# A change to a kernel

A Trainium2 kernel in raw Bass. Each change is traced through the code before it is run; then its result is given, and at the end why.

## The inputs

The reference program's inputs, by name, type and shape:

~~~text
x: float32 [8, 64, 512]
ctx_1024: float32 [8, 1601, 512]
mask_SxS2_ik0: int32 [64, 1601]
L0_xattn_Wq: float32 [512, 512]
L0_xattn_Wk: float32 [512, 512]
L0_xattn_Wv: float32 [512, 512]
L0_xattn_gru_wih: float32 [1536, 512]
L0_xattn_gru_whh: float32 [1536, 512]
L0_xattn_gru_bih: float32 [1536]
L0_xattn_gru_bhh: float32 [1536]
L0_xattn_slot_norm_w: float32 [512]
L0_xattn_input_norm_w: float32 [512]
L0_attn_ln_w: float32 [512]
L0_attn_ln_b: float32 [512]
L0_attn_A_log: float32 [512, 16]
L0_attn_B_mat: float32 [512, 16]
L0_attn_C_mat: float32 [512, 16]
L0_attn_D_vec: float32 [512]
L0_attn_out_w: float32 [512, 512]
L0_attn_out_b: float32 [512]
L0_attn_ln2_w: float32 [512]
L0_attn_ln2_b: float32 [512]
L0_attn_ffn1_w: float32 [2048, 512]
L0_attn_ffn1_b: float32 [2048]
L0_attn_ffn2_w: float32 [512, 2048]
L0_attn_ffn2_b: float32 [512]
L0_ffn_conv_w: float32 [512, 512, 3]
L0_ffn_conv_b: float32 [512]
L0_ffn_wqkv: float32 [1536, 512]
L0_ffn_bqkv: float32 [1536]
L0_ffn_wo: float32 [512, 512]
L0_ffn_bo: float32 [512]
L0_ffn_ln1_g: float32 [512]
L0_ffn_ln1_b: float32 [512]
L0_ffn_gate_w: float32 [512, 8]
L0_ffn_gate_b: float32 [8]
L0_ffn_w1: float32 [8, 512, 2048]
L0_ffn_b1: float32 [8, 2048]
L0_ffn_w2: float32 [8, 2048, 512]
L0_ffn_b2: float32 [8, 512]
L0_ffn_ln2_g: float32 [512]
L0_ffn_ln2_b: float32 [512]
L1_xattn_Wq: float32 [512, 512]
L1_xattn_bq: float32 [512]
L1_xattn_Wk: float32 [512, 512]
L1_xattn_bk: float32 [512]
L1_xattn_Wv: float32 [512, 512]
L1_xattn_bv: float32 [512]
L1_xattn_Wo: float32 [512, 512]
L1_xattn_bo: float32 [512]
L1_attn_Wq: float32 [512, 512]
L1_attn_bq: float32 [512]
L1_attn_Wk: float32 [512, 512]
L1_attn_bk: float32 [512]
L1_attn_Wv: float32 [512, 512]
L1_attn_bv: float32 [512]
L1_attn_Wo: float32 [512, 512]
L1_attn_bo: float32 [512]
L1_ffn_router_w: float32 [512, 8]
L1_ffn_w1: float32 [8, 512, 2048]
L1_ffn_w2: float32 [8, 2048, 512]
~~~

## The kernel

This version passes the check below. Parts that the changes do not touch are left out, as marked.

~~~python
import numpy as np
import concourse.bass as bass
from concourse import mybir
from contextlib import ExitStack, contextmanager
FP32, BF16, I32 = mybir.dt.float32, mybir.dt.bfloat16, mybir.dt.int32
FP32R = mybir.dt.float32r
ALU, ACT, AX = mybir.AluOpType, mybir.ActivationFunctionType, mybir.AxisListType
B, S, D = 8, 64, 512
T = B * S
P = 128
KC = D // P
M = 1601
MT = -(-M // P)
# ... lines 14 to 16 left out
H, HD = 16, 32
G = H // KC
E_, F = 8, 2048
# ... lines 20 to 22 left out
RING = 4
MB = MP // 4
NEG = -1e30
# ... lines 26 to 38 left out
    VAT[_k] = _n
    _n += _w
NVEC = _n
ROWS = [("gate_b", 8), ("bv3", D), ("bv4", D), ("bv5", D), ("iota_slot", D), ("iota_e", 4 * E_), ("in_last", 1)]
RAT, _n = {}, 0
for _k, _w in ROWS:
# ... lines 45 to 51 stand in the diff
class Steps:
    def __init__(self, sems, own_key, marks, new):
        self.sems, self.own_key, self.marks, self.new = sems, own_key, marks, new
        self.count, self.i, self.inside = {}, None, None
    def load(self, key, name=None, by=16):
        self.count[key] = self.count.get(key, 0) + by
# ... lines 58 to 60 left out
    def step(self, name=None, by=1):
        return self.load(self.own_key, name, by)
    def same(self, name, other=None):
        self.new.at[name] = self.new.at[other] if other else (self.own_key, self.count[self.own_key], self.inside)
    def done(self, name, back=0):
        key, n, loop = self.marks.at.get(name, (self.own_key, 1, None))
        per, reps = self.marks.per.get((loop, key), (0, 1))
        if loop is None:
            return self.sems[key], n
        if loop == self.inside:
            assert n - per * back >= 0, (name, n, per)
            return self.sems[key], n - per * back + self.i * per
        return self.sems[key], n + per * (reps - 1)
    def last(self, *names, back=0):
        last = {}
        for name in names:
            key, n, _ = self.marks.at.get(name, (self.own_key, 1, None))
            if n >= last.get(key, (0, None))[0]:
                last[key] = n, name
        return [self.done(name, back) for _, name in last.values()]
    def ahead(self, name, key, loop):
        self.new.at[name] = (key, self.count[key], loop)
    def own(self):
        n = self.count.get(self.own_key, 0)
        if self.inside is not None:
            n = n + self.i * self.marks.per.get((self.inside, self.own_key), (0, 1))[0]
        return self.sems[self.own_key], n
    @contextmanager
    def loop(self, eng, name, reps):
        before = dict(self.count)
# ... lines 91 to 104 left out
def build(nc, marks, new, t, stages=(1, 2, 3, 4, 5, 6)):
    ctx = ExitStack()
    with ctx:
        address = {}
        def sb(name, shape, dt=FP32):
            address[name] = nc.sbuf_base
            return ctx.enter_context(nc.sbuf_tensor(name, shape, dt))
        def part(name, of, k=0, n=D):
            return nc.alloc_sbuf_tensor_at(name, [P, KC, n], FP32R, offset=address[of] + round(4 * k * KC * D))
        X = sb("X", [P, KC, T])
        TS = [sb(f"T{k}", [P, KC, T]) for k in range(6)]
        ring = [sb(f"ring{s}", [P, KC, D]) for s in range(RING)]
        RA, RB, RC = (sb(n, [P, MT * D]) for n in ("RA", "RB", "RC"))
        n0 = HALF[0][1]
        CT = [RA[:, 0:KC * n0 * P].rearrange("p (c m) -> p c m", c=KC),
              RA[:, KC * n0 * P:KC * MP].rearrange("p (c m) -> p c m", c=KC)]
        CN = [RB[:, 0:n0 * D].rearrange("p (m d) -> p m d", d=D),
              RB[:, n0 * D:MT * D].rearrange("p (m d) -> p m d", d=D)]
        RA4 = [RA[:, k * 2048:(k + 1) * 2048].rearrange("p (c m) -> p c m", c=KC) for k in range(3)]
# ... lines 124 to 129 stand in the diff
        gw = sb("gw", [P, 2, KC, E_])
        kconv = sb("kconv", [P, KC, S])
        RN = sb("RN", [P, B, MT])
        bsum = sb("bsum", [P, 12])
        inws = sb("inws", [P, 4])
        rstd = sb("rstd", [P, T])
        misc = sb("misc", [P, 512])
# ... lines 137 to 151 left out
        SLH, SLL = part("state_high", "RA", 2), part("state_low", "T1")
        SNH, SNL = part("update_high", "T5"), part("update_low", "PTs")
# ... lines 154 to 158 left out
        PS = ctx.enter_context(nc.psum_tensor("PS", [P, 8, 512], FP32))
# ... lines 160 to 166 left out
        def bank(k, n=512):
            return PS[:, k, 0:n]
# ... lines 169 to 185 left out
        slot, before, place = {}, {}, 0
        last = [None] * RING
# ... lines 188 to 216 left out
        bank_reader = {}
        def linear_pe(pe, at, tag, terms, banks, outs, after=(), chunks=None):
            for due in at.last(*after):
                pe.wait_ge(*due)
            for n, oc in enumerate(outs):
                k = banks[n % len(banks)]
                if bank_reader.get(k):
                    pe.wait_ge(*at.done(bank_reader[k]))
                for a, (w, x) in enumerate(terms):
                    if n == 0:
                        pe.wait_ge(*at.done(w))
                    for c in range(KC):
                        if chunks and n == 0 and a == 0:
                            pe.wait_ge(*at.done(f"{chunks}.{c}"))
                        mm = pe.matmul(bank(k), wt(w)[:, c, oc * P:(oc + 1) * P], x[:, c, :],
                                          start=(a == 0 and c == 0), stop=(a == len(terms) - 1 and c == KC - 1))
                mm.then_inc(*at.step(f"{tag}.{oc}"))
                bank_reader[k] = f"{tag}.{oc}.out"
            for w, _ in terms:
                at.same(w + ".used")
# ... lines 237 to 270 left out
        def norm_mean(pe, at, tag, x, after, k0=0):
# ... lines 272 to 281 left out
        def norm_scale(pe, at, tag, k0=0):
# ... lines 283 to 298 left out
        def norm_dve(dve, at, tag, x, y, w=None, b=None, xc=None, k0=0):
# ... lines 300 to 325 left out
        A_ = PTs[:, :, :]
# ... lines 327 to 334 left out
        GRU = [("whh0", "r", 0, True, False), ("whh2", "gh", 4, True, True), ("wih0", "r", 0, False, True),
# ... lines 336 to 350 left out
        def s1_pool(pool, at):
# ... lines 352 to 376 left out
            for it in range(3):
                L, N = f"s1.{it}", f"s1.{it + 1}"
# ... lines 379 to 407 left out
        def s1_pe(pe, at):
# ... lines 409 to 444 left out
            for it in range(3):
                L = f"s1.{it}"
                def scores(b, h):
                    m0, mt = HALF[h]
                    w = mt * S
                    if h == 0:
                        pe.wait_ge(*at.done(f"{L}.qb.{b}"))
                    for u in (0, 1):
                        pe.wait_ge(*at.done(f"{L}.ct{h}.{u}.{b}"))
                    for j in (0, 1):
                        pe.wait_ge(*at.done(bank_reader[2 * h + j]))
                        for c in range(KC):
                            for u in (0, 1):
                                mm = pe.matmul(PS[u * S:(u + 1) * S, 2 * h + j, 0:w], QP[:, c, u * S:(u + 1) * S],
                                               CT1[u][h][:, c, j * w:(j + 1) * w], start=(c == 0), stop=(c == KC - 1))
                        bank_reader[2 * h + j] = f"{L}.S{h}.{b}.out"
                    mm.then_inc(*at.step(f"{L}.S{h}.{b}"))
# ... lines 462 to 514 left out
                def recurrent(k):
                    w, tag, banks, first, last = GRU[k]
                    xh, xl, ready = (SLH, SLL, "state") if w[:3] == "whh" else (SNH, SNL, "update")
# ... lines 518 to 561 left out
        def s1_act(act, at):
# ... lines 563 to 565 left out
            def merged_out(j, kcs):
                g = GATES[j]
                for kc in kcs:
# ... lines 569 to 571 left out
                    act.activation(SPARE[j][kc], bank(MBANK[j][kc]).rearrange("p (c k) -> p c k", c=KC), ACT.Copy,
                                   scale=v("in_w", kc)).then_inc(*at.step(f"s1.m{g}.{kc}.out"))
# ... lines 574 to 579 left out
            def squares(b, h):
# ... lines 581 to 598 left out
            for it in range(3):
# ... lines 600 to 622 left out
                def exps(b, h):
                    m0, mt = HALF[h]
                    x = A_[:, m0:m0 + mt, :]
                    act.wait_ge(*at.done(f"{L}.sub{h}.{b}"))
                    act.activation(x, x, ACT.Exp).then_inc(*at.step(f"{L}.exp{h}.{b}"))
# ... lines 628 to 712 left out
            dve.tensor_tensor(kconv[:, :, 0:1], kconv[:, :, 0:1], vec[:, VAT["D"]:VAT["D"] + 4].unsqueeze(2), ALU.add).then_inc(*at.step("s2.response"))
            dve.wait_ge(*at.own())
        def s1_dve(dve, at):
# ... lines 716 to 720 left out
            def squares(b, h):
                m0, mt = HALF[h]
                dve.wait_ge(*at.done(f"s1.0.cn{h}.1.{b}"))
                for m in range(m0, m0 + mt):
                    dve.wait_ge(*at.own())
                    dve.scalar_tensor_tensor(out=unused[2], in0=cn(1, m), scalar=1.0, in1=cn(1, m), op0=ALU.mult, op1=ALU.mult,
                                             accum_out=ssq[:, 1, m:m + 1]).then_inc(*at.step())
# ... lines 728 to 741 left out
            for it in range(3):
# ... lines 743 to 764 left out
                def weights(b, h):
                    m0, mt = HALF[h]
                    x, sm = A_[:, m0:m0 + mt, :], stat[2 + h]
# ... lines 768 to 783 left out
                def normalise(b):
                    dve.wait_ge(*at.done(f"{L}.den.{b}"))
                    dve.tensor_scalar(rden, PS[:, DBANK[b], 448:449], 1e-6, None, ALU.add).then_inc(*at.step(f"{L}.rd.{b}"))
                    dve.wait_ge(*at.own())
                    dve.reciprocal(rden, rden).then_inc(*at.step())
                    dve.wait_ge(*at.own())
                    if b:
                        dve.wait_ge(*at.done(f"{L}.UT.{b - 1}"))
                    dve.tensor_scalar(UN, bank(6), rden, None, ALU.mult).then_inc(*at.step(f"{L}.un.{b}"))
# ... lines 793 to 945 left out
        def split_dve(dve, at, tag, x):
            for c in range(KC):
                dve.wait_ge(*at.done(f"{tag}.high{c}"))
                dve.tensor_tensor(XL[:, c, :], x[:, c, :], XH[:, c, :].bitcast(FP32), ALU.subtract).then_inc(*at.step(f"{tag}.split"))
# ... lines 950 to 954 left out
        def s2_pool(pool, at):
            pool.wait_ge(*at.done("s2.decay"))
            pool.tensor_tensor(pw[:, 0], abc[:, 1], abc[:, 2], ALU.mult).then_inc(*at.step())
            for j in range(1, S):
                pool.wait_ge(*at.own())
                pool.tensor_tensor(pw[:, j], pw[:, j - 1], abc[:, 0], ALU.mult).then_inc(*at.step("s2.powers"))
            first_low_pool(pool, at, FFN)
        def s2_pe(pe, at):
# ... lines 963 to 978 left out
            for due in at.last("s2.split", *(f"s2.out.{c}.out" for c in range(KC))):
                pe.wait_ge(*due)
# ... lines 981 to 983 left out
        def s2_act(act, at):
# ... lines 985 to 989 left out
            for c in CONV_PE:
                act.wait_ge(*at.done(f"s2.lags.{c}.{S // LAGS - 1}"))
                n = pe_from[c] * S
                act.activation(Y2[:, c, n:T], bank(c)[:, n:T], ACT.Silu).then_inc(*at.step())
# ... lines 994 to 1000 left out
        def s2_dve(dve, at):
# ... lines 1002 to 1006 left out
            for c, b0, b1 in dve_shares:
                dve.tensor_scalar(Y2[:, c, b0 * S:b1 * S], N2[:, c, b0 * S:b1 * S], kconv[:, c, 0:1], None, ALU.mult).then_inc(*at.step("s2.conv"))
            for j in range(1, S):
                for c, b0, b1 in dve_shares:
                    dve.wait_ge(sems["vector_done"], at.count["vector_done"] - len(dve_shares) + 1)
                    dve.scalar_tensor_tensor(out=y[:, c, b0:b1, j:S], in0=xn[:, c, b0:b1, 0:S - j], scalar=kconv[:, c, j:j + 1],
                                                 in1=y[:, c, b0:b1, j:S], op0=ALU.mult, op1=ALU.add).then_inc(*at.step("s2.conv"))
            for c in range(KC):
                dve.wait_ge(*at.done(f"s2.out.{c}"))
                dve.scalar_tensor_tensor(out=R2[:, c, :], in0=bank(c), scalar=v("out_b", c), in1=R2[:, c, :],
                                             op0=ALU.add, op1=ALU.add).then_inc(*at.step(f"s2.out.{c}.out"))
            at.same("s2.res", "s2.out.3.out")
# ... lines 1019 to 1021 left out
            for c in range(KC):
                dve.tensor_tensor(X[:, c, :], X[:, c, :], R2[:, c, :], ALU.add).then_inc(*at.step())
            expert_dve(dve, at, "s2.ffn", FFN, TS[3])
            for c in range(KC):
                dve.wait_ge(*at.done(f"s2.ffn.y{c}"))
                dve.wait_ge(*at.own())
# ... lines 1028 to 1102 stand in the diff
                for g in range(KC):
                    act.wait_ge(*at.done(f"{tag}.T{bp}.{g}"))
# ... lines 1105 to 1151 stand in the diff
                if tt == 0:
                    pe.wait_ge(*at.done(w))
                for c in range(KC):
# ... lines 1155 to 1163 stand in the diff
        X3, Q3, K3, V3, O3 = TS[1], TS[2], TS[3], TS[4], TS[0]
        def MOE(k):
            return f"s3.moe.{EXPERT[k]}"
        PB = RA[:, 0:E_ * T].rearrange("p (e t) -> p e t", e=E_)
        gl = misc[:, 64:96].rearrange("p (a e) -> p a e", e=E_)
        gm, gs = misc[:, 96:100], misc[:, 100:104]
        gT = misc[0:E_, 0:0 + 512]
        ga = RC[:, 0:32].rearrange("p (a e) -> p a e", e=E_)
        gst = RC[:, 64:128]
        def gate_pe(pe, at, tag, x, w, after):
            for due in at.last(*after):
                pe.wait_ge(*due)
# ... lines 1176 to 1183 left out
        def gate_act(act, at, tag):
            act.wait_ge(*at.done(f"{tag}.sub"))
            act.activation(ga, ga, ACT.Exp).then_inc(*at.step(f"{tag}.exp"))
        def gate_dve(dve, at, tag, bias):
            ps = PS[:, 0, 0:32].rearrange("p (a e) -> p a e", e=E_)
            bc = lambda a: a.unsqueeze(2).broadcast_to([P, 4, E_])
            dve.wait_ge(*at.done(f"{tag}.logits"))
            if bias:
                dve.tensor_tensor(ga, ps, row("gate_b", E_).unsqueeze(1).broadcast_to([P, 4, E_]), ALU.add).then_inc(*at.step(f"{tag}.logits.out"))
            else:
                dve.tensor_copy(ga, ps).then_inc(*at.step(f"{tag}.logits.out"))
            dve.wait_ge(*at.own())
            dve.tensor_reduce(gst[:, 0:4], ga, AX.X, ALU.max).then_inc(*at.step())
            dve.wait_ge(*at.own())
            dve.tensor_tensor(ga, ga, bc(gst[:, 0:4]), ALU.subtract).then_inc(*at.step(f"{tag}.sub"))
            dve.wait_ge(*at.done(f"{tag}.exp"))
            dve.tensor_reduce(gst[:, 4:8], ga, AX.X, ALU.add).then_inc(*at.step())
            dve.wait_ge(*at.own())
            dve.reciprocal(gst[:, 4:8], gst[:, 4:8]).then_inc(*at.step())
            dve.wait_ge(*at.own())
            dve.tensor_tensor(ga, ga, bc(gst[:, 4:8]), ALU.mult).then_inc(*at.step(f"{tag}.probs"))
        def s3_pool(pool, at):
            if 2 in stages:
# ... lines 1207 to 1213 stand in the diff
            norm_pe(pe, at, "s3.ln", X, chunk_steps("s2.ffn.y", ".out") if 2 in stages else ["x"])
            for due in at.last("s3.padded", "s3.pad"):
                pe.wait_ge(*due)
            for oc in range(KC):
                if bank_reader.get(oc):
                    pe.wait_ge(*at.done(bank_reader[oc]))
# ... lines 1220 to 1223 left out
                        mm = pe.matmul(bank(oc), wt(f"s3.conv{k}")[:, c, oc * P:(oc + 1) * P], XPAD[:, c, :, k:k + S],
                                          start=(k == 0 and c == 0), stop=(k == 2 and c == KC - 1))
                mm.then_inc(*at.step(f"s3.cv.{oc}"))
                bank_reader[oc] = f"s3.cv.{oc}.out"
            for k in range(3):
                at.same(f"s3.conv{k}.used", "s3.cv.3")
# ... lines 1230 to 1237 stand in the diff
            pe.wait_ge(*at.done("s3.g.probs"))
            for tt in range(4):
                mm = pe.transpose(PS[0:E_, 1, tt * P:(tt + 1) * P], ga[:, tt, :], C["ident"])
            mm.then_inc(*at.step("s3.gT"))
            pe.wait_ge(*at.done("s3.gT.out"))
            for x in range(E_):
# ... lines 1244 to 1246 left out
                mm = pe.matmul(bank(k), C["ident"][0:E_, x:x + 1].broadcast_to([E_, P]), gT, start=True, stop=True)
                mm.then_inc(*at.step(f"s3.pb.{x}"))
            for due in at.last("s3.pb.6.out", "s3.pb.7.out", "s3.split"):
                pe.wait_ge(*due)
# ... lines 1251 to 1255 left out
        def s3_act(act, at):
# ... lines 1257 to 1265 left out
            act.activation(gT, PS[0:E_, 1, :], ACT.Copy).then_inc(*at.step("s3.gT.out"))
# ... lines 1267 to 1269 left out
            with at.loop(act, "s3.loop", E_) as i:
                expert_act(act, at, "s3.moe", MOE, ACT.Relu, lambda k: vec[:, bass.ds(i * 16 + (VAT["b1"] + k), 1)], TS[0], True)
            norm_act(act, at, "s3.ln2", "eps5", X3)
        def s3_dve(dve, at):
            norm_dve(dve, at, "s3.ln", X, TS[0], xc=TS[0])
# ... lines 1275 to 1282 stand in the diff
                                             op0=ALU.add, op1=ALU.add).then_inc(*at.step(f"s3.o.{c}.out"))
            dve.wait_ge(*at.own())
            norm_dve(dve, at, "s3.ln1", X3, X3, w="ln1_g", b="ln1_b", xc=X3)
            gate_dve(dve, at, "s3.g", True)
            split_dve(dve, at, "s3", X3)
# ... lines 1288 to 1290 left out
            with at.loop(dve, "s3.loop", E_) as i:
                expert_dve(dve, at, "s3.moe", MOE, TS[0])
                for c in range(KC):
                    dve.wait_ge(*at.done(f"s3.moe.y{c}"))
                    dve.wait_ge(*at.own())
                    dve.scalar_tensor_tensor(out=tmp[:, c, :], in0=bank(4 + c), scalar=vec[:, bass.ds(i * 4 + (VAT["b2"] + c), 1)],
                                                 in1=PB[:, i, :], op0=ALU.add, op1=ALU.mult).then_inc(*at.step(f"s3.moe.y{c}.out"))
                    dve.wait_ge(*at.own())
                    dve.tensor_tensor(acc[:, c, :], acc[:, c, :], tmp[:, c, :], ALU.add).then_inc(*at.step())
            dve.wait_ge(*at.own())
            dve.wait_ge(*at.done("s3.moe.y3"))
            for c in range(KC):
                dve.tensor_tensor(X3[:, c, :], X3[:, c, :], acc[:, c, :], ALU.add).then_inc(*at.step(f"s3.x5.{c}"))
# ... lines 1304 to 1307 left out
            for c in range(KC):
                dve.tensor_tensor(X[:, c, :], X[:, c, :], acc[:, c, :], ALU.add).then_inc(*at.step(f"x3.{c}"))
# ... lines 1310 to 1326 left out
        SCALE = HD ** -0.5
# ... lines 1328 to 1332 left out
        def s4_pool(pool, at):
# ... lines 1334 to 1336 left out
            for b in range(B):
                N, L = f"s4.{b}", f"s4.{b - 1}"
# ... lines 1339 to 1347 left out
                pool.tensor_tensor(CL[0][:, :, :], CT[0][:, :, :], CH[0][:, :, :].bitcast(FP32), ALU.subtract).then_inc(*at.step(f"{N}.low0"))
# ... lines 1349 to 1352 left out
        def s4_pe(pe, at):
            norm_pe(pe, at, "s4.ln", X, chunk_steps("x3.") if 3 in stages else ["x"])
            linear_pe(pe, at, "s4.q", [("s4.wq", N4)], (0, 1, 2, 3), range(KC), chunks="s4.ln.done")
            for due in at.last("s4.wk.low", "s4.wv.low", *(f"s4.q.{c}.out" for c in range(KC))):
                pe.wait_ge(*due)
            (wkh, wkl), (wvh, wvl) = W4["wk"], W4["wv"]
            def keys(b, h):
                N = f"s4.{b}"
# ... lines 1361 to 1378 left out
            def vals(b, h, js):
                N = f"s4.{b}"
# ... lines 1381 to 1396 left out
            def scores(b, g, h):
                N = f"s4.{b}"
                if g == 0 and h == 0:
                    pe.wait_ge(*at.done(f"{N}.qs"))
                    pe.wait_ge(*at.done("s4.pad"))
                    pe.wait_ge(*at.done(f"{N}.K1.7.out"))
                for turn, heads in enumerate(((0, 1, 2, 3), (1, 0, 3, 2))):
                    for a in heads:
                        q, jj = a // 2, (a % 2) ^ turn
                        if not turn and a % 2 == 0 and (g or h):
                            pe.wait_ge(*at.done(f"{N}.m{g}.0.{q}" if h else f"{N}.m{g - 1}.1.{q}"))
                        r, j = slice(a * HD, (a + 1) * HD), 2 * h + jj
                        mm = pe.matmul(PS[(a % 2) * S:(a % 2 + 1) * S, 2 * q + jj, 0:MB], QS[r, g, :], KT[r, g, j * MB:(j + 1) * MB],
                                       start=True, stop=True)
                        if turn and a % 2 == 0:
                            mm.then_inc(*at.step(f"{N}.S{g}.{h}.{q}"))
            def transposes(b, g, k, q):
                N = f"s4.{b}"
# ... lines 1415 to 1426 left out
            def values(b, g, k):
                N = f"s4.{b}"
                m0, n = TG[k]
                s = (g * NG + k) * 2
                if k == 0 and (g or b):
                    pe.wait_ge(*at.done(f"{N}.o{g - 1}.out" if g else f"s4.{b - 1}.o{KC - 1}.out"))
                for due in at.last(f"{N}.t{s}.out", f"{N}.t{s + 1}.out"):
                    pe.wait_ge(*due)
                for j in range(n):
                    for q in (0, 1):
                        f = (2 * g + q) * S
                        mm = pe.matmul(PS[q * S:(q + 1) * S, 6, 0:P], VT[:, m0 + j, f:f + S], turned[(s + q) % 4][:, j, :],
                                       start=(m0 + j == 0), stop=(m0 + j == MT - 1))
                mm.then_inc(*at.step(f"{N}.v{g}.{k}"))
# ... lines 1441 to 1468 left out
            N = f"s4.{B - 1}"
# ... lines 1470 to 1479 left out
        def s4_act(act, at):
# ... lines 1481 to 1489 left out
            def keys_out(b, h):
                N = f"s4.{b}"
# ... lines 1492 to 1500 left out
            def exps(b, g, q):
                N = f"s4.{b}"
                x = prob[2 * (g % 2) + q]
                act.wait_ge(*at.done(f"{N}.m{g}.1.{q}"))
                act.activation(x, x, ACT.Exp, bias=least4[g % 2][q][:, 1:2], scale=-1.0,
                               accum_out=total4[g % 2][q]).then_inc(*at.step(f"{N}.exp{g}.{q}"))
            def turn_out(b, s):
                to, of = turn_wait(act, at, b, s)
# ... lines 1509 to 1520 left out
        def s4_dve(dve, at):
            dve.wait_ge(*at.done("mask"))
# ... lines 1523 to 1526 left out
            dve.tensor_scalar(maskneg[:, :], keep, -NEG, NEG, ALU.mult, ALU.add).then_inc(*at.step())
            dve.tensor_reduce(flag, keep, AX.X, ALU.max).then_inc(*at.step("s4.flag"))
            norm_dve(dve, at, "s4.ln", X, N4, xc=N4)
            for w in ("wk", "wv"):
                dve.wait_ge(*at.done(f"s4.{w}.high"))
                dve.tensor_tensor(W4[w][1][:, :, :], wt(f"s4.{w}")[:, :, :], W4[w][0][:, :, :].bitcast(FP32), ALU.subtract).then_inc(*at.step(f"s4.{w}.low"))
            for c in range(KC):
                dve.wait_ge(*at.done(f"s4.q.{c}.out"))
            def maxima(b, g, h, q):
                N, a = f"s4.{b}", g % 2
                dve.wait_ge(*at.done(f"{N}.S{g}.{h}.{q}"))
                if h:
                    dve.wait_ge(*at.done(f"{N}.m{g}.0.{q}"))
                cols = slice(2 * h * MB, 2 * (h + 1) * MB)
                dve.tensor_tensor_reduce(out=prob[2 * a + q][:, cols].rearrange("p (j m) -> p j m", m=MB),
                                         in0=PS[:, 2 * q:2 * q + 2, 0:MB], in1=maskneg[:, cols].rearrange("p (j m) -> p j m", m=MB),
                                         scale=-SCALE, scalar=least4[a][q][:, 0:1] if h else 3e38, op0=ALU.add, op1=ALU.min,
                                         accum_out=least4[a][q][:, h:h + 1]).then_inc(*at.step(f"{N}.m{g}.{h}.{q}"))
            def normalise(b, g, q):
                x, sm = prob[2 * (g % 2) + q], total4[g % 2][q]
                dve.wait_ge(*at.done(f"s4.{b}.exp{g}.{q}"))
                dve.reciprocal(sm, sm).then_inc(*at.step())
                dve.wait_ge(*at.own())
                dve.tensor_scalar(x, x, sm, flag, ALU.mult, ALU.mult).then_inc(*at.step(f"s4.{b}.p{g}.{q}"))
            def values_in(b, h, js):
                N = f"s4.{b}"
                m0, mt = HALF[h]
                for j in js:
                    dve.wait_ge(*at.done(f"{N}.V{h}.{j}"))
                    dve.tensor_tensor(VT[:, m0 + j, :], bank(4 + (m0 + j) % 2), row("bv4", D), ALU.add).then_inc(*at.step(f"{N}.V{h}.{j}.out"))
                    if h == 0 and j < KC:
                        dve.wait_ge(*at.done(f"{N}.high1.{j}"))
                        dve.tensor_tensor(CL[1][:, j, :], CT[1][:, j, :], CH[1][:, j, :].bitcast(FP32), ALU.subtract).then_inc(*at.step(f"{N}.low1"))
            def turn_out(b, s):
                to, of = turn_wait(dve, at, b, s)
                dve.tensor_copy(to, of).then_inc(*at.step(f"s4.{b}.t{s}.out"))
            def out(b, g):
                N = f"s4.{b}"
                dve.wait_ge(*at.done(f"{N}.v{g}.{NG - 1}"))
                for q in (0, 1):
                    for r in (0, 1):
                        k = q * S + r * HD
                        dve.tensor_copy(O4[k:k + HD, g, b * S:(b + 1) * S], PS[k:k + HD, 6, r * S:(r + 1) * S]).then_inc(*at.step(f"{N}.o{g}.out"))
            for b in range(B):
# ... lines 1571 to 1584 left out
                for g in range(KC):
# ... lines 1586 to 1590 left out
                    if g + 1 < KC:
                        normalise(b, g + 1, 0)
                    turn_out(b, g * 2 * NG + BY_DVE[1])
                    if g + 1 < KC:
                        normalise(b, g + 1, 1)
                    out(b, g)
            for c in range(KC):
                dve.wait_ge(*at.done(f"s4.wo_.{c}"))
                dve.scalar_tensor_tensor(out=X[:, c, :], in0=bank(c), scalar=v("bo4", c), in1=X[:, c, :],
                                             op0=ALU.add, op1=ALU.add).then_inc(*at.step(f"s4.wo_.{c}.out"))
# ... lines 1601 to 1613 stand in the diff
                dve.tensor_tensor(tmp[:, c, :], bank(banks[c]), trig[:, 1, :], ALU.mult).then_inc(*at.step(f"{tag}.{c}.out"))
                dve.tensor_tensor(x[:, c, :], x[:, c, :], trig[:, 0, :], ALU.mult).then_inc(*at.step())
                dve.wait_ge(*at.own())
                dve.tensor_tensor(x[:, c, :], x[:, c, :], tmp[:, c, :], ALU.add).then_inc(*at.step(f"{tag}.done"))
        def s5_pool(pool, at):
            if 4 in stages:
                pool.wait_ge(*at.done("s4.S3.1.1"))
# ... lines 1621 to 1635 stand in the diff
            linear_out(act, at, "s5.q", (0, 1, 2, 3), range(KC), lambda ps, c: act.activation(Q5[:, c, :], ps, ACT.Identity, bias=v("bq5", c)))
            linear_out(act, at, "s5.k", (4, 5, 6, 7), range(KC), lambda ps, c: act.activation(K5[:, c, :], ps, ACT.Identity, bias=v("bk5", c)))
            attn_act(act, at, "s5.at")
        def s5_dve(dve, at):
            norm_dve(dve, at, "s5.ln", X, N5, xc=N5)
            dve.wait_ge(*at.done("trig"))
# ... lines 1642 to 1648 stand in the diff
                                             op0=ALU.add, op1=ALU.add).then_inc(*at.step(f"s5.o.{c}.out"))
            at.same("x5", "s5.o.3.out")
        N6, XT, SEL, SELG, SELT, EIN = TS[0], TS[1], TS[2], TS[3], TS[4], TS[5]
        YS = TS[1]
        EB = QB
# ... lines 1654 to 1658 left out
        def s6_pe(pe, at):
            norm_pe(pe, at, "s6.ln", X, chunk_steps("s5.o.", ".out") if 5 in stages else ["x"])
            gate_pe(pe, at, "s6.g", N6, 1, ["s6.ln.done"])
            for tt in range(4):
# ... lines 1663 to 1667 left out
                mm.then_inc(*at.step(f"s6.xt{tt}"))
# ... lines 1669 to 1676 left out
            for due in at.last("s6.sel", "s6.pos.out", *(f"s6.xt{k}.out" for k in range(4))):
                pe.wait_ge(*due)
# ... lines 1679 to 1688 left out
            for due in at.last(*(f"s6.ein{k}.out" for k in range(4)), *(f"s6.selt{k}.out" for k in range(4))):
                pe.wait_ge(*due)
# ... lines 1691 to 1802 left out
        def _(sync):
# ... lines 1804 to 1806 left out
            for name, tile in order:
# ... lines 1808 to 1831 left out
                else:
# ... lines 1833 to 1836 left out
                    with at.loop(sync, "s6.loop", E_ // 2 - 1) as i:
                        for n in range(AHEAD6, 2 * AHEAD6):
                            sync.wait_ge(*at.done(f"s6.w{n - AHEAD6}.used"))
                            sync.dma_start(wt6(n), t["experts6"][i, n]).then_inc(*at.load(home6[n % AHEAD6][1], f"s6.w{n}"))
                        for n in range(AHEAD6):
                            sync.wait_ge(*at.done(f"s6.w{n + AHEAD6}.used"))
                            sync.dma_start(wt6(n), t["experts6"][i + 1, n]).then_inc(*at.load(home6[n][1]))
                    for n in range(AHEAD6, 2 * AHEAD6):
                        sync.wait_ge(*at.done(f"s6.w{n - AHEAD6}.used"))
                        sync.dma_start(wt6(n), t["experts6"][E_ // 2 - 1, n]).then_inc(*at.load(home6[n % AHEAD6][1]))
            sync.wait_ge(*at.done(f"x{max(stages)}"))
            sync.dma_start(t["out"], X[:, :, :]).then_inc(*at.load("out_stored", "stored"))
            sync.wait_ge(sems["out_stored"], 16)
        @block.gpsimd
        def _(pool):
            at = Steps(sems, "pool_done", marks, new)
# ... lines 1853 to 1855 left out
            pool.dma_start(PR[:, 0, :].bitcast(I32), t["mask"]).then_inc(*at.load("mask_loaded", "mask"))
# ... lines 1857 to 1860 left out
        def _(act):
            at = Steps(sems, "scalar_done", marks, new)
            act.wait_ge(*at.done("x"))
            act.activation(rstd[:, 2 * P:2 * P + 1], C["ident"][:, 0:1], ACT.Copy).then_inc(*at.step(by=AHEAD))
# ... lines 1865 to 1868 left out
        def _(pe):
# ... lines 1870 to 1872 left out
            pe.matmul(bank(7, 1), C["ident"], C["ident"][:, 0:1], start=True, stop=True).then_inc(*at.step(by=AHEAD))
# ... lines 1874 to 1877 left out
        def _(dve):
            at = Steps(sems, "vector_done", marks, new)
            dve.wait_ge(*at.done("x"))
            dve.tensor_copy(idb[:, :], C["ident"]).then_inc(*at.step("idb", AHEAD))
# ... lines 1882 to 1887 left out
def layout(i):
# ... lines 1889 to 1909 left out
    eps = {"eps5": np.full((P, 1), 1e-5, np.float32), "eps6": np.full((P, 1), 1e-6, np.float32)}
    vecs = np.concatenate([eps[n] if n in eps else f(src[n]).reshape(-1, P).T for n, _ in VECS], axis=1)
    rep = lambda a: np.broadcast_to(a, (P, a.shape[-1]))
    rows = np.concatenate([rep(f(f0 + "gate_b")), rep(f(f0 + "bqkv")[2 * D:]), rep(f("L1_xattn_bv")), rep(f("L1_attn_bv")),
                           rep(np.arange(D, dtype=np.float32)), rep(np.tile(np.arange(E_, dtype=np.float32), 4)),
                           (np.arange(P)[:, None] < MLAST).astype(np.float32)], axis=1)
# ... lines 1916 to 1927 stand in the diff
    mask[:, :M] = np.concatenate([f("mask_SxS2_ik0")] * 2)
    return {
        "x": feat(f("x")), "ctxN": ctx.reshape(B, MT, P, D).transpose(0, 2, 1, 3),
        "ctxT": ctx.reshape(B, MP, KC, P).transpose(0, 3, 2, 1), "mask": mask,
        "tiles": np.stack([_tiles(w)[0] for w in tiles]),
        "experts3": experts(f(f0 + "w1"), f(f0 + "w2")),
        "experts6": experts(f("L1_ffn_w1"), f("L1_ffn_w2")).reshape(E_ // 2, 2, 8, P, KC, D).transpose(0, 2, 1, 3, 4, 5).reshape(E_ // 2, 16, P, KC, D),
        "vecs": vecs, "rows": rows, "gates": gates, "abc": abc,
        "squares": squares.transpose(1, 0, 2), "trig": np.stack([np.cos(ang), np.sin(ang)], axis=1),
# ... lines 1937 to 1953 left out
~~~

## The check

Each version is built for the chip and then run in the instruction-level simulator with its race detector on. The run must end, and the outputs must be finite and agree with the reference within bounds. A version can fail by a data race, a semaphore race, a deadlock, NaN or inf, wrong values, a read of memory that it has not written, or a refusal by the build. The simulator fills memory that was never written with NaN and refuses most reads of bytes that still belong to an earlier tile.

## Change 1, to the kernel above

~~~diff
--- before.py
+++ after.py
@@ -45,7 +45,7 @@
     RAT[_k] = _n
     _n += _w
 NROW = _n
-SQ = ["ident", "ones_d", "ones", "blockmask", "causal", "earlier", "rot"]
+SQ = ["ident", "ones_d", "ones", "causal0", "causal1", "earlier", "rot"]
 class Marks:
     def __init__(self):
         self.at, self.per = {}, {}
@@ -124,6 +124,7 @@
         RB4 = [RB[:, k * 2048:(k + 1) * 2048].rearrange("p (c m) -> p c m", c=KC) for k in range(3)]
         RC4 = [RC[:, k * 2048:(k + 1) * 2048].rearrange("p (c m) -> p c m", c=KC) for k in range(3)]
         sq = sb("sq", [P, len(SQ), P])
+        causal = sq[:, SQ.index("causal0"):SQ.index("causal0") + 2, :].rearrange("p a (b k) -> p (a b) k", k=S)
         C = {n: sq[:, k, :] for k, n in enumerate(SQ)}
         vec = sb("vec", [P, NVEC])
         rows = sb("rows", [P, NROW])
@@ -1028,75 +1029,57 @@
                 dve.scalar_tensor_tensor(out=X[:, c, :], in0=bank(4 + c), scalar=v("ffn2_b", c), in1=X[:, c, :],
                                              op0=ALU.add, op1=ALU.add).then_inc(*at.step(f"s2.ffn.y{c}.out"))
             at.same("x2", "s2.ffn.y3.out")
-        KBD = [RB4[0], RB4[1]]
         PT = RC4[1]
         probs = [x.rearrange("p c (h k) -> p (c h) k", k=P) for x in (RC4[0], RA4[0])]
-        least = [misc[:, 0:H], misc[:, 16:16 + H]]
+        raw5 = [RB[:, k * 1024:(k + 1) * 1024].rearrange("p (h k) -> p h k", k=S) for k in (0, 1)]
+        peak = [misc[:, 0:H], misc[:, 16:16 + H]]
         sums = [misc[:, 32:32 + H], misc[:, 48:48 + H]]
         probsT = PT.rearrange("p c (h k) -> p (c h) k", k=P)
         NBP = T // P
-        HALF_H = H // 2
-        def attn_pool(pool, at, tag, K, ready):
-            for x in KBD:
-                pool.memset(x[:, :, :], 0.0).then_inc(*at.step(f"{tag}.zero"))
-            pool.wait_ge(*at.own())
-            for due in at.last(*ready):
-                pool.wait_ge(*due)
-            for bp in range(1, NBP):
-                if bp >= 2:
-                    pool.wait_ge(*at.done(f"{tag}.S{bp - 2}"))
-                for a in range(G):
-                    pool.tensor_copy(KBD[bp % 2][a * HD:(a + 1) * HD, :, a * P:(a + 1) * P],
-                                        K[a * HD:(a + 1) * HD, :, bp * P:(bp + 1) * P]).then_inc(*at.step(f"{tag}.kb{bp}"))
-        def attn_pe(pe, at, tag, Q, V, ready):
-            def scores(bp):
-                pe.wait_ge(*at.done(f"{tag}.kb{bp}"))
-                for g in range(KC):
-                    if bp:
-                        pe.wait_ge(*at.done(f"{tag}.masked{bp - 1}.{g // 2}"))
-                    elif bank_reader.get(g):
-                        pe.wait_ge(*at.done(bank_reader[g]))
-                    mm = pe.matmul(bank(g), Q[:, g, bp * P:(bp + 1) * P], KBD[bp % 2][:, g, :], start=True, stop=True)
-                    if g % 2:
-                        mm.then_inc(*at.step(f"{tag}.S{bp}.{g // 2}"))
-                at.same(f"{tag}.S{bp}")
-            def values(bp):
-                for g in range(KC):
-                    pe.wait_ge(*at.done(f"{tag}.p{bp}.{g // 2}"))
-                    k = 4 + g % 3
+        def attn_pool(pool, at, tag):
+            for k, x in enumerate(probs):
+                pool.memset(x, 0.0).then_inc(*at.step(f"{tag}.zero{k}"))
+        def scores_pe(pe, at, tag, Q, K, bp):
+            if bp:
+                pe.wait_ge(*at.done(f"{tag}.raw{bp - 1}"))
+            else:
+                for k in range(G):
                     if bank_reader.get(k):
                         pe.wait_ge(*at.done(bank_reader[k]))
-                    for a in range(G):
-                        mm = pe.transpose(PS[:, k, a * P:(a + 1) * P], probs[bp % 2][:, G * g + a, :], C["ident"])
-                    mm.then_inc(*at.step(f"{tag}.T{bp}.{g}"))
-                    bank_reader[k] = f"{tag}.T{bp}.{g}.out"
-                if bank_reader.get(7):
-                    pe.wait_ge(*at.done(bank_reader[7]))
-                for g in range(KC):
-                    pe.wait_ge(*at.done(f"{tag}.T{bp}.{g}.out"))
-                    for a in range(G):
-                        h = G * g + a
-                        mm = pe.matmul(PS[a * HD:(a + 1) * HD, 7, g * P:(g + 1) * P], V[:, bp, h * HD:(h + 1) * HD],
-                                          probsT[:, h, :], start=True, stop=True)
-                mm.then_inc(*at.step(f"{tag}.O{bp}"))
-                bank_reader[7] = f"{tag}.O{bp}.out"
-            for due in at.last(*ready):
-                pe.wait_ge(*due)
-            scores(0)
-            scores(1)
-            for bp in range(NBP):
-                values(bp)
-                if bp + 2 < NBP:
-                    scores(bp + 2)
             for g in range(KC):
-                bank_reader[g] = f"{tag}.masked{NBP - 1}.1"
+                for a in range(G):
+                    r = slice(a * HD, (a + 1) * HD)
+                    for u in (0, 1):
+                        m = slice((2 * bp + u) * S, (2 * bp + u + 1) * S)
+                        mm = pe.matmul(PS[u * S:(u + 1) * S, a, g * S:(g + 1) * S], Q[r, g, m], K[r, g, m], start=True, stop=True)
+            mm.then_inc(*at.step(f"{tag}.S{bp}"))
+            if bp == NBP - 1:
+                bank_reader.update({k: f"{tag}.raw{bp}" for k in range(G)})
+        def values_of(pe, at, tag, V, bp):
+            for g in range(KC):
+                if g == 0:
+                    pe.wait_ge(*at.done(f"{tag}.p{bp}"))
+                k = 4 + g % 3
+                if bank_reader.get(k):
+                    pe.wait_ge(*at.done(bank_reader[k]))
+                for a in range(G):
+                    mm = pe.transpose(PS[:, k, a * P:(a + 1) * P], probs[bp % 2][:, G * a + g, :], C["ident"])
+                mm.then_inc(*at.step(f"{tag}.T{bp}.{g}"))
+                bank_reader[k] = f"{tag}.T{bp}.{g}.out"
+            if bank_reader.get(7):
+                pe.wait_ge(*at.done(bank_reader[7]))
+            for g in range(KC):
+                pe.wait_ge(*at.done(f"{tag}.T{bp}.{g}.out"))
+                for a in range(G):
+                    h = G * g + a
+                    mm = pe.matmul(PS[a * HD:(a + 1) * HD, 7, g * P:(g + 1) * P], V[:, bp, h * HD:(h + 1) * HD],
+                                      probsT[:, h, :], start=True, stop=True)
+            mm.then_inc(*at.step(f"{tag}.O{bp}"))
+            bank_reader[7] = f"{tag}.O{bp}.out"
         def attn_act(act, at, tag):
             def exps(bp):
-                for h in range(H):
-                    if h % HALF_H == 0:
-                        act.wait_ge(*at.done(f"{tag}.least{bp}.{h // HALF_H}"))
-                    act.activation(probs[bp % 2][:, h, :], probs[bp % 2][:, h, :], ACT.Exp, bias=least[bp % 2][:, h:h + 1],
-                                   accum_out=sums[bp % 2][:, h:h + 1]).then_inc(*at.step(f"{tag}.exp{bp}.{h // HALF_H}"))
+                act.wait_ge(*at.done(f"{tag}.sub{bp}"))
+                act.activation(raw5[bp % 2], raw5[bp % 2], ACT.Exp, scale=HD ** -0.5).then_inc(*at.step(f"{tag}.exp{bp}"))
             exps(0)
             exps(1)
             for bp in range(NBP):
@@ -1105,47 +1088,56 @@
                     if bp:
                         act.wait_ge(*at.done(f"{tag}.O{bp - 1}"))
                     act.activation(PT[:, g, :], bank(4 + g % 3), ACT.Copy).then_inc(*at.step(f"{tag}.T{bp}.{g}.out"))
-                if bp and bp + 1 < NBP:
-                    exps(bp + 1)
-        def attn_dve(dve, at, tag, K, ready, O, mask):
-            dve.wait_ge(*at.done(f"{tag}.zero"))
-            for due in at.last(*ready):
-                dve.wait_ge(*due)
-            for a in range(G):
-                dve.tensor_copy(KBD[0][a * HD:(a + 1) * HD, :, a * P:(a + 1) * P],
-                                K[a * HD:(a + 1) * HD, :, 0:P]).then_inc(*at.step(f"{tag}.kb0"))
+                if bp + 2 < NBP:
+                    exps(bp + 2)
+        def attn_dve(dve, at, tag, O, mask, values):
             def maxima(bp):
-                if bp >= 2:
-                    dve.wait_ge(*at.done(f"{tag}.T{bp - 2}.3"))
-                for q in (0, 1):
-                    dve.wait_ge(*at.done(f"{tag}.S{bp}.{q}"))
-                    x, m = probs[bp % 2][:, q * HALF_H:(q + 1) * HALF_H, :], least[bp % 2][:, q * HALF_H:(q + 1) * HALF_H]
-                    dve.scalar_tensor_tensor(out=x, in0=PS[:, 2 * q:2 * q + 2, :].rearrange("p g (a k) -> p (g a) k", k=P),
-                                                 scalar=HD ** -0.5, in1=mask.unsqueeze(1).broadcast_to([P, HALF_H, P]),
-                                                 op0=ALU.mult, op1=ALU.add).then_inc(*at.step(f"{tag}.masked{bp}.{q}"))
+                x, m = raw5[bp % 2], peak[bp % 2]
+                ps = PS[:, 0:G, 0:KC * S].rearrange("p a (g k) -> p a g k", k=S)
+                dve.wait_ge(*at.done(f"{tag}.S{bp}"))
+                if mask:
+                    dve.tensor_tensor(x.rearrange("p (a g) k -> p a (g k)", a=G), PS[:, 0:G, 0:KC * S],
+                                      causal.rearrange("p g k -> p (g k)").unsqueeze(1).broadcast_to([P, G, KC * S]), ALU.add).then_inc(*at.step(f"{tag}.raw{bp}"))
                     dve.wait_ge(*at.own())
                     dve.tensor_reduce(m, x, AX.X, ALU.max).then_inc(*at.step())
                     dve.wait_ge(*at.own())
-                    dve.tensor_scalar(m, m, -1.0, None, ALU.mult).then_inc(*at.step(f"{tag}.least{bp}.{q}"))
+                    dve.tensor_tensor(x, x, m.unsqueeze(2).broadcast_to([P, H, S]), ALU.subtract).then_inc(*at.step(f"{tag}.sub{bp}"))
+                    return
+                dve.tensor_reduce(m.rearrange("p (a g) -> p a g", a=G), ps, AX.X, ALU.max).then_inc(*at.step())
+                dve.wait_ge(*at.own())
+                dve.tensor_tensor(x.rearrange("p (a g) k -> p a g k", a=G), ps,
+                                  m.rearrange("p (a g) -> p a g", a=G).unsqueeze(3).broadcast_to([P, G, KC, S]), ALU.subtract).then_inc(*at.step(f"{tag}.sub{bp}"))
+                at.same(f"{tag}.raw{bp}", f"{tag}.sub{bp}")
+            def normalise(bp):
+                x, sm = raw5[bp % 2], sums[bp % 2]
+                dve.wait_ge(*at.done(f"{tag}.exp{bp}"))
+                dve.tensor_reduce(sm, x, AX.X, ALU.add).then_inc(*at.step())
+                dve.wait_ge(*at.own())
+                dve.reciprocal(sm, sm).then_inc(*at.step())
+                dve.wait_ge(*at.own())
+                if bp >= 2:
+                    dve.wait_ge(*at.done(f"{tag}.T{bp - 2}.3"))
+                else:
+                    dve.wait_ge(*at.done(f"{tag}.zero{bp}"))
+                for u in (0, 1):
+                    r = slice(u * S, (u + 1) * S)
+                    dve.tensor_tensor(probs[bp % 2][r, :, r], x[r, :, :], sm[r, :].unsqueeze(2).broadcast_to([S, H, S]), ALU.mult).then_inc(*at.step(f"{tag}.p{bp}"))
             def out(bp):
                 dve.wait_ge(*at.done(f"{tag}.O{bp}"))
                 dve.tensor_copy(O[:, :, bp * P:(bp + 1) * P], PS[:, 7, :].rearrange("p (g k) -> p g k", k=P)).then_inc(*at.step(f"{tag}.O{bp}.out"))
             maxima(0)
+            values(0, 2)
             maxima(1)
+            values(2, 4)
             for bp in range(NBP):
-                for q in (0, 1):
-                    x, sm = probs[bp % 2][:, q * HALF_H:(q + 1) * HALF_H, :], sums[bp % 2][:, q * HALF_H:(q + 1) * HALF_H]
-                    dve.wait_ge(*at.done(f"{tag}.exp{bp}.{q}"))
-                    dve.reciprocal(sm, sm).then_inc(*at.step())
-                    dve.wait_ge(*at.own())
-                    dve.tensor_tensor(x, x, sm.unsqueeze(2).broadcast_to([P, HALF_H, P]), ALU.mult).then_inc(*at.step(f"{tag}.p{bp}.{q}"))
+                normalise(bp)
+                if bp + 2 < NBP:
+                    maxima(bp + 2)
                 if bp:
                     out(bp - 1)
-                    if bp + 1 < NBP:
-                        maxima(bp + 1)
             out(NBP - 1)
-        def values_pe(pe, at, tag, w, x, banks):
-            for tt in range(T // P):
+        def values_pe(pe, at, tag, w, x, banks, tts=range(T // P)):
+            for tt in tts:
                 k = banks[tt % len(banks)]
                 if bank_reader.get(k):
                     pe.wait_ge(*at.done(bank_reader[k]))
@@ -1155,9 +1147,10 @@
                     mm = pe.matmul(bank(k), x[:, c, tt * P:(tt + 1) * P], wt(w)[:, c, :], start=(c == 0), stop=(c == KC - 1))
                 mm.then_inc(*at.step(f"{tag}.{tt}"))
                 bank_reader[k] = f"{tag}.{tt}.out"
-            at.same(w + ".used", f"{tag}.3")
-        def values_dve(dve, at, tag, V, bias, banks):
-            for tt in range(T // P):
+            if tts[-1] == T // P - 1:
+                at.same(w + ".used", f"{tag}.3")
+        def values_dve(dve, at, tag, V, bias, banks, tts=range(T // P)):
+            for tt in tts:
                 dve.wait_ge(*at.done(f"{tag}.{tt}"))
                 dve.tensor_tensor(V[:, tt, :], bank(banks[tt % len(banks)]), row(bias, D), ALU.add).then_inc(*at.step(f"{tag}.{tt}.out"))
         XPAD = RC[:, 4200:4200 + KC * B * (S + 2)].rearrange("p (c b s) -> p c b s", c=KC, b=B)
@@ -1207,7 +1200,7 @@
                 pool.wait_ge(*at.done("x2"))
             pool.memset(XPAD[:, :, :, 0:1], 0.0).then_inc(*at.step())
             pool.memset(XPAD[:, :, :, S + 1:S + 2], 0.0).then_inc(*at.step("s3.pad"))
-            attn_pool(pool, at, "s3.at", K3, [f"s3.k.{c}.out" for c in range(KC)])
+            attn_pool(pool, at, "s3.at")
             with at.loop(pool, "s3.loop", E_) as i:
                 first_low_pool(pool, at, MOE)
         def s3_pe(pe, at):
@@ -1230,8 +1223,17 @@
             cv = [f"s3.cv.{c}.out" for c in range(KC)]
             linear_pe(pe, at, "s3.q", [("s3.wq", X3)], (4, 5, 6, 7), range(KC), cv)
             linear_pe(pe, at, "s3.k", [("s3.wk", X3)], (0, 1, 2, 3), range(KC))
-            values_pe(pe, at, "s3.v", "s3.wv", X3, (4, 5, 6, 7))
-            attn_pe(pe, at, "s3.at", Q3, V3, [f"s3.q.{c}.out" for c in range(KC)] + [f"s3.v.{c}.out" for c in range(4)])
+            for due in at.last(*(f"s3.q.{c}.out" for c in range(KC)), *(f"s3.k.{c}.out" for c in range(KC))):
+                pe.wait_ge(*due)
+            scores_pe(pe, at, "s3.at", Q3, K3, 0)
+            values_pe(pe, at, "s3.v", "s3.wv", X3, (4, 5, 6, 7), range(0, 2))
+            scores_pe(pe, at, "s3.at", Q3, K3, 1)
+            values_pe(pe, at, "s3.v", "s3.wv", X3, (4, 5, 6, 7), range(2, 4))
+            scores_pe(pe, at, "s3.at", Q3, K3, 2)
+            for bp in range(NBP):
+                values_of(pe, at, "s3.at", V3, bp)
+                if bp + 3 < NBP:
+                    scores_pe(pe, at, "s3.at", Q3, K3, bp + 3)
             linear_pe(pe, at, "s3.o", [("s3.wo", O3)], (0, 1, 2, 3), range(KC), ["s3.at.O3.out"])
             norm_pe(pe, at, "s3.ln1", X3, [f"s3.o.{c}.out" for c in range(KC)])
             gate_pe(pe, at, "s3.g", X3, 0, ["s3.ln1.done"])
@@ -1275,8 +1277,7 @@
             dve.wait_ge(*at.own())
             dve.tensor_copy(XPAD[:, :, :, 1:S + 1].rearrange("p c b s -> p (c b) s"),
                                 TS[0][:, :, :].rearrange("p c (b s) -> p (c b) s", s=S)).then_inc(*at.step("s3.padded"))
-            values_dve(dve, at, "s3.v", V3, "bv3", (4, 5, 6, 7))
-            attn_dve(dve, at, "s3.at", K3, [f"s3.k.{c}.out" for c in range(KC)], O3, C["blockmask"])
+            attn_dve(dve, at, "s3.at", O3, False, lambda a, b: values_dve(dve, at, "s3.v", V3, "bv3", (4, 5, 6, 7), range(a, b)))
             for c in range(KC):
                 dve.wait_ge(*at.done(f"s3.o.{c}"))
                 dve.scalar_tensor_tensor(out=X3[:, c, :], in0=bank(c), scalar=v("bo3", c), in1=X3[:, c, :],
@@ -1601,13 +1602,13 @@
             at.same("x4", "s4.wo_.3.out")
         N5, Q5, K5, V5, O5 = TS[0], TS[1], TS[2], TS[3], TS[4]
         trig = RC[:, 4200:4200 + 2 * T].rearrange("p (a s) -> p a s", a=2)
-        def rotate_pe(pe, at, tag, x, outs, banks):
-            for c in range(KC):
-                pe.wait_ge(*at.done(outs[c]))
-                if bank_reader.get(banks[c]):
-                    pe.wait_ge(*at.done(bank_reader[banks[c]]))
-                pe.matmul(bank(banks[c]), C["rot"], x[:, c, :], start=True, stop=True).then_inc(*at.step(f"{tag}.{c}"))
-                bank_reader[banks[c]] = f"{tag}.{c}.out"
+        def rotate_pe(pe, at, tag, x, of, cs, k0):
+            for c in cs:
+                pe.wait_ge(*at.done(f"{of}.{c}.out"))
+                if bank_reader.get(k0 + c):
+                    pe.wait_ge(*at.done(bank_reader[k0 + c]))
+                pe.matmul(bank(k0 + c), C["rot"], x[:, c, :], start=True, stop=True).then_inc(*at.step(f"{tag}.{c}"))
+                bank_reader[k0 + c] = f"{tag}.{c}.out"
         def rotate_dve(dve, at, tag, x, tmp, banks):
             for c in range(KC):
                 dve.wait_ge(*at.done(f"{tag}.{c}"))
@@ -1621,15 +1622,24 @@
             pool.dma_start(trig, t["trig"]).then_inc(*at.load("mask_loaded", "trig"))
             if 4 in stages:
                 pool.wait_ge(*at.done("s4.v3.3"))
-            attn_pool(pool, at, "s5.at", K5, ["s5.kr.done"])
+            attn_pool(pool, at, "s5.at")
         def s5_pe(pe, at):
             norm_pe(pe, at, "s5.ln", X, chunk_steps("s4.wo_.", ".out") if 4 in stages else ["x"])
             linear_pe(pe, at, "s5.q", [("s5.wq", N5)], (0, 1, 2, 3), range(KC), chunks="s5.ln.done")
-            linear_pe(pe, at, "s5.k", [("s5.wk", N5)], (4, 5, 6, 7), range(KC))
-            rotate_pe(pe, at, "s5.qr", Q5, [f"s5.q.{c}.out" for c in range(KC)], (0, 1, 2, 3))
-            rotate_pe(pe, at, "s5.kr", K5, [f"s5.k.{c}.out" for c in range(KC)], (4, 5, 6, 7))
-            values_pe(pe, at, "s5.v", "s5.wv", N5, (0, 1, 2, 3))
-            attn_pe(pe, at, "s5.at", Q5, V5, ["s5.qr.done"] + [f"s5.v.{c}.out" for c in range(4)])
+            for c in range(KC):
+                linear_pe(pe, at, "s5.k", [("s5.wk", N5)], (4 + c,), (c,))
+                rotate_pe(pe, at, "s5.qr", Q5, "s5.q", (c,), 0)
+            for c in range(KC):
+                rotate_pe(pe, at, "s5.kr", K5, "s5.k", (c,), 4)
+                values_pe(pe, at, "s5.v", "s5.wv", N5, (0, 1, 2, 3), range(c, c + 1))
+            pe.wait_ge(*at.done("s5.kr.done"))
+            scores_pe(pe, at, "s5.at", Q5, K5, 0)
+            scores_pe(pe, at, "s5.at", Q5, K5, 1)
+            scores_pe(pe, at, "s5.at", Q5, K5, 2)
+            for bp in range(NBP):
+                values_of(pe, at, "s5.at", V5, bp)
+                if bp + 3 < NBP:
+                    scores_pe(pe, at, "s5.at", Q5, K5, bp + 3)
             linear_pe(pe, at, "s5.o", [("s5.wo", O5)], (0, 1, 2, 3), range(KC), ["s5.at.O3.out"])
         def s5_act(act, at):
             norm_act(act, at, "s5.ln", "eps5", N5)
@@ -1642,7 +1652,7 @@
             rotate_dve(dve, at, "s5.qr", Q5, TS[4], (0, 1, 2, 3))
             rotate_dve(dve, at, "s5.kr", K5, TS[5], (4, 5, 6, 7))
             values_dve(dve, at, "s5.v", V5, "bv5", (0, 1, 2, 3))
-            attn_dve(dve, at, "s5.at", K5, ["s5.kr.done"], O5, C["causal"])
+            attn_dve(dve, at, "s5.at", O5, True, lambda a, b: None)
             for c in range(KC):
                 dve.wait_ge(*at.done(f"s5.o.{c}"))
                 dve.scalar_tensor_tensor(out=X[:, c, :], in0=bank(c), scalar=v("bo5", c), in1=X[:, c, :],
@@ -1916,12 +1926,11 @@
     gates = np.stack([f(f0 + "gate_w").reshape(KC, P, E_), f("L1_ffn_router_w").reshape(KC, P, E_)]).transpose(2, 0, 1, 3)
     abc = np.stack([f(a0 + n).reshape(KC, P, N_STATE) for n in ("A_log", "B_mat", "C_mat")]).transpose(2, 0, 1, 3).reshape(P, 3, -1)
     r = np.arange(P)
-    same = (r[:, None] // S) == (r[None] // S)
     rot = np.zeros((P, P), np.float32)
     rot[r[1::2], r[::2]] = -1
     rot[r[::2], r[1::2]] = 1
-    squares = np.stack([np.eye(P), np.full((P, P), 1 / D), np.ones((P, P)), np.where(same, 0, NEG),
-                        np.where(same & (r[None] <= r[:, None]), 0, NEG), r[:, None] < r[None], rot]).astype(np.float32)
+    squares = np.stack([np.eye(P), np.full((P, P), 1 / D), np.ones((P, P)), np.where(r[None] % S <= r[:, None] % S, 0, NEG), np.where(r[None] % S <= r[:, None] % S, 0, NEG),
+                        r[:, None] < r[None], rot]).astype(np.float32)
     ang = np.outer(np.arange(S, dtype=np.float32), (1.0 / np.float32(10000.0) ** (np.arange(0, HD, 2, dtype=np.float32) / HD)))
     ang = np.tile(ang[:, (r % HD) // 2].T, (1, B)).astype(np.float32)
     mask = np.zeros((P, MP), np.int32)
~~~

### Trace

1. Diff in order.
 - `SQ`: "blockmask" and "causal" become "causal0", "causal1". A view `causal` [P,4,64] covers both.
 - `KBD` (RB floats 0..4095) goes. `raw5` takes RB floats 0..2047, and `peak` takes the place of `least`.
 - `attn_pool` now zeroes `probs` (RC4[0], RA4[0]) and counts `zero0`, `zero1`.
 - `scores_pe` writes banks 0..3, and `values_of` uses banks 4..6 and 7.
 - ACT exponentiates `raw5`. DVE gets new `maxima`, `normalise` and loop order.
 - `values_pe`/`values_dve` take `tts`, `rotate_pe` takes a chunk list, and s3 and s5 are rewired.
 - The host `squares` stack changes.

2. Shapes. H·S = 16·64 = 1024, so `raw5[1]` ends at float 2048, inside RB. `SQ` keeps seven entries, and "earlier" and "rot" keep indices 5 and 6, matching the host stack. Each mask square holds 0 where key%64 <= query%64. Columns 0..255 of `causal` are thus four copies of a 64-key mask, matching `PS[:, 0:G, 0:KC*S]`. Whether an omitted line still names the old squares cannot be seen.

3. Score matmul: `Q[r, g, m]` and `K[r, g, m]` are [32,64]; the output is [64,64] at partitions 0 or 64. Could two row tiles share a bank? Row group a writes only bank a, since the output is `PS[u*S:.., a, ..]`. Column tiles u=0 and u=1 share the bank on different partitions, which the Trainium skill's TensorE and PSUM pages allow. Each matmul has start=True and nothing accumulates, so clearing bits costs nothing.

4. Head order. Bank a, columns g, is true head 4g+a, stored at index 4a+g. The transpose reads `probs[..][:, G * a + g, :]` into columns a·P of bank k. ACT copies that to PT[:, g], which makes `probsT[:, 4g+a]`; V uses h = G*g+a. The heads agree.

5. Block diagonal. `probs[r, :, r]` writes quadrants (0..63, 0..63) and (64..127, 64..127). Who writes the remainder before the full 128-wide transpose? The memset does: `zero0` is waited at bp=0 and `zero1` at bp=1, and bp=2,3 touch the same blocks only. `if bp >= 2: wait T{bp-2}.3` protects the transpose reads. No unwritten byte is read.

6. Memset timing. In s3 it follows the x2 wait on the pool queue; XPAD begins at RC float 4200 and does not overlap. In s5 it follows `s4.S3.1.1` and `s4.v3.3`, the last scores and values of stage 4 by name. PE finishes matmuls in order, so earlier readers on PE are past. The aliases for these names and the homes of O4 and the norm scratch are left out, so no fault can be drawn there.

7. Operands. Unmasked: `tensor_reduce` reads [P,4,4,64] from PSUM and writes [P,4,4]. The subtract has one PSUM input and one broadcast SBUF input, each with three free dimensions. VectorE may take one PSUM tensor. The `normalise` operands all start at partition 0 or all at 64, so quadrants agree. Pool memsets SBUF only.

8. s3 order. PE: S0, v.0, v.1, S1 (waits raw0), v.2, v.3, S2 (waits raw1), values_of(0), S3 (waits raw2). DVE: maxima(0) gives raw0 and sub0, values(0,2), maxima(1), values(2,4), normalise(0), maxima(2). v.2 and v.3 precede S2 on PE, so DVE reaches them, and nothing circles. v uses banks 4,5 then 6,7, with readers `s3.q.*.out`.

9. ACT: exps(0), exps(1), then T0 copies, exps(2), T1 copies (wait O0), exps(3), T2, T3. exps(2) needs sub2, from maxima(2), which needs only S2. normalise(2) needs exp2 and T0.3; both come. normalise(1) precedes maxima(3), which waits S3; PE issues S3 after O0 and raw2. O1 needs `O0.out`, and out(0) follows maxima(3). O2 needs `O1.out`, and out(1) follows normalise(2). The last trip, bp=3: normalise(3) waits exp3 and T1.3, then out(2), out(3). Every wait is met.

10. Removed `ready` waits. values_of reads V with `p{bp}` waited. In s3 both V evacuation calls precede normalise(0) on DVE, and in s5 `values_dve` precedes attn_dve. The DVE count at p0 therefore includes them. s5 scores wait `s5.kr.done`; the qr steps come earlier on the same in-order DVE count. In s3 q and k outputs are waited explicitly.

11. s5 banks. k.c goes to 4+c; qr.c to c after `s5.q.c.out`; kr.c to 4+c after `s5.k.c.out`; v.c to c after `s5.qr.c.out`. S0 waits the readers `s5.v.0..3.out`. DVE drains qr 0..3, kr 0..3, v 0..3, and PE issues all qr first, so no cycle forms. `at.same("s5.wk.used")` is overwritten by each call and ends at chunk 3; the weight cannot be replaced early. `s5.wv.used` is set only at tt=3.

12. Bank reuse. raw{bp} in the unmasked case aliases sub{bp}, after both PSUM reads. In the masked case it is the single PSUM read. `bank_reader` 0..3 becomes raw3 at bp=3, and linear "o" uses it. Bank 4 is used twice per bp, and g=3 waits `T{bp}.0.out`.

13. Same-engine reuse on DVE. normalise(0) reads `raw5[0]` and `sums[0]`; maxima(2) rewrites `raw5[0]`. Unmasked: the first instruction writes `peak`, then `wait_ge(*at.own())` comes before x is written. Masked: the first tensor_tensor writes x directly after the reads, with only S2 waited, and S2 depends on raw1, not p0. Is that a race? It is a write after a read on one strict-FIFO queue. The Trainium skill's VectorE page says the next op does not start until the pipe empties, and its stale-data measurements concern a read after a write. The earlier op has taken its inputs. Its outputs go to `probs`, not `raw5`. Physically this holds; the remaining doubt is how strictly the detector treats it.

14. Each read after a write in the new DVE code has an own-wait: add then reduce in the masked branch, reduce then subtract, reduce then reciprocal, reciprocal then multiply. The two multiplies touch disjoint partitions. The exp in place waits sub, and normalise waits exp.

15. Numbers. Unmasked: exp(scale·(x−max)) equals the scaled softmax. Masked: −1e30 survives the max subtraction and gives exp 0; the diagonal is never masked, so sums are at least about 1. The batch-cross block is never computed and stays zero, as the old mask made it.

16. Weighing. No circular wait, stale read or wrong index was found. The riskiest new access is the masked write to `raw5[0]` behind normalise(0), closed by in-order DVE execution. Next is the early memset of `probs`, closed by `pool.wait_ge(*at.done("s4.v3.3"))`. The forecast is a pass, with a data race as the main alternative.

Verdict before the run: it passes the check (chance of passing: 77 in 100).

### Result

The version failed with a data race.

~~~text
RaceCondition: Single-core race (core 0)
WRITE(RB) without proper synchronization with prior op READ(RB) which is DVE instruction #1833, but this WRITE is only synchronized with DVE instructions through #1832.
Prior Instruction I-17244 : DVE TensorTensor wait:S[pool_done]>=95 out=[dt.float32@RC_set:[[6656, 64], [128, 16], [1, 64]]] in=[dt.float32@RB_set:[[6656, 64], [1, 1024]], dt.float32@misc_set+32:[[512, 64], [1, 16], [0, 64]]] op=AluOpType.mult  update:S[vector_done]++1
Current Instruction I-17247 : DVE TensorTensor wait:S[tensor_done]>=1373 out=[dt.float32@RB_set:[[6656, 128], [1, 1024]]] in=[dt.float32@PS_set:[[4096, 128], [512, 4], [1, 256]], dt.float32@sq_set+384:[[896, 128], [0, 4], [1, 256]]] op=AluOpType.add  update:S[vector_done]++1
~~~

## Trying a fix

Step 13 named this access and dismissed it. #1833 is `normalise(0)`'s first multiply, reading `raw5[0]` (RB, 1024 floats); the WRITE is masked `maxima(2)`, whose `S2` wait covers DVE only through #1832. It needs an own-count wait there, which also covers `maxima(3)` behind `normalise(1)`.

~~~diff
--- before.py
+++ after.py
@@ -1097,4 +1097,5 @@
                 dve.wait_ge(*at.done(f"{tag}.S{bp}"))
                 if mask:
+                    dve.wait_ge(*at.own())
                     dve.tensor_tensor(x.rearrange("p (a g) k -> p a (g k)", a=G), PS[:, 0:G, 0:KC * S],
                                       causal.rearrange("p g k -> p (g k)").unsqueeze(1).broadcast_to([P, G, KC * S]), ALU.add).then_inc(*at.step(f"{tag}.raw{bp}"))
~~~

The wait counts both multiplies of the preceding `normalise` before `raw5` is rewritten, for bp=2 and bp=3 alike. It waits only on steps already issued by DVE, so it adds no count and no cycle. The unmasked branch already waits before writing `x`, and `sums`, `peak` and `probs` are then covered too. What remains is a later fault in stage 5 or 6 that this race hid, such as an alias in left-out lines; a pass is likely. Chance of passing: 88 in 100.

The patched version passed the check.

The run confirms the ordering for the masked branch; the patched version was not run on a chip. The patch cures the fault. At bp=2 and bp=3 the wait ends at the second multiply; at bp=1 it also waits for `sub0`, an order that the message does not ask for. One reading is false: "whose `S2` wait covers DVE only through #1832". S2 reaches back only to `raw1`; #1832 likely comes from the own-wait after the reciprocal.

## Why change 1 failed

Under this race detector, a DVE write over bytes that an earlier DVE instruction reads needs a wait or an explicit drain; the message shows such a pair. Before the change `maxima` waited for `T{bp-2}.3`, which follows the multiplies; that wait now guards `probs`.

On the chip (not run), the Trainium skill's VectorE page models the add, at partition 0 after a multiply at 64, as held; by that model, only the checker objects.

The trace in hindsight. Step 13 reached the exact pair and closed it wrongly. It asked whether that is a race and answered "Physically this holds", leaving the detector as a doubt. The check includes that detector, so the chip argument could not settle the forecast.

Its grounds were also incomplete. The VectorE page adds that a next op that is not held starts earlier, so the pipe-empties sentence alone does not settle the order; the held rule was not applied. The two branches of `maxima` gave the contrast: the unmasked one has `dve.wait_ge(*at.own())` before its subtract, which is needed there for `m` and also covers the earlier reads of `raw5`. The masked branch had no such wait before its first write.

Step 16 repeats the error with "closed by in-order DVE execution". Its second risk, the early memset, is not what the message reports, and the patched version keeps it unchanged.

To carry over. When a two-slot buffer is refilled on the engine that also reads it, find the semaphore wait or explicit drain that covers the last read on each branch before the first write; under this race detector, order on one DVE queue is not enough.
